# A change to a kernel

A Trainium2 kernel in raw Bass. Each change is traced through the code before it is run; then its result is given, and at the end why.

## The inputs

From the reference program:

~~~python
kernel_name = 'mk_xattn_seq_d2_seqx_r8_2d439c'
~~~

The reference program's inputs, by name, type and shape:

~~~text
x: float32 [8, 56, 256]
ctx_2048: float32 [8, 1500, 256]
mask_BxS2_bf1: bool [8, 1500]
L0_xattn_Wq: float32 [256, 256]
L0_xattn_Wk: float32 [256, 256]
L0_xattn_Wv: float32 [256, 256]
L0_xattn_Wo: float32 [256, 256]
L0_xattn_ln_gamma: float32 [256]
L0_xattn_ln_beta: float32 [256]
L0_xattn_gate: float32 [1]
L1_xattn_ln1_scale: float32 [256]
L1_xattn_ln1_offset: float32 [256]
L1_xattn_wq1: float32 [256, 2048]
L1_xattn_bq1: float32 [2048]
L1_xattn_wk1: float32 [256, 2048]
L1_xattn_bk1: float32 [2048]
L1_xattn_wv1: float32 [256, 2048]
L1_xattn_bv1: float32 [2048]
L1_xattn_wo1: float32 [2048, 256]
L1_xattn_bo1: float32 [256]
L1_xattn_bias_k1: float32 [1, 1, 16, 128]
L1_xattn_bias_v1: float32 [1, 1, 16, 128]
L1_xattn_ln2_scale: float32 [256]
L1_xattn_ln2_offset: float32 [256]
L1_xattn_wq2: float32 [256, 2048]
L1_xattn_bq2: float32 [2048]
L1_xattn_wk2: float32 [256, 2048]
L1_xattn_bk2: float32 [2048]
L1_xattn_wv2: float32 [256, 2048]
L1_xattn_bv2: float32 [2048]
L1_xattn_wo2: float32 [2048, 256]
L1_xattn_bo2: float32 [256]
L1_xattn_bias_k2: float32 [1, 1, 16, 128]
L1_xattn_bias_v2: float32 [1, 1, 16, 128]
L1_xattn_ln_mlp_scale: float32 [256]
L1_xattn_ln_mlp_offset: float32 [256]
L1_xattn_w_fc1: float32 [256, 1024]
L1_xattn_b_fc1: float32 [1024]
L1_xattn_w_fc2: float32 [1024, 256]
L1_xattn_b_fc2: float32 [256]
~~~

## The kernel

This version passes the check below. Parts that the changes do not touch are left out, as marked.

~~~python
from contextlib import ExitStack
import concourse.bass as bass
from concourse import mybir
F32 = mybir.dt.float32
F32R = mybir.dt.float32r
U8 = mybir.dt.uint8
ALU = mybir.AluOpType
ACT = mybir.ActivationFunctionType
AX = mybir.AxisListType
P = 128
B = 8
TQ = 56
D = 256
DH = D // P
S = 1500
H = 16
HD0 = D // H
K = 128
NQ = B * TQ
ROWS = H * TQ
TILES = ROWS // P
GT = B * TILES
CH = -(-S // P)
TAIL = S - (CH - 1) * P
SB = S // 3
GRP = CH // 3
F = 1024
EPS = 1e-5
QC = 2 * TQ
NS = 4
KC = S // CH
UNITS = (TILES + 1) // 2
NU = B * UNITS
GROUPS = [CH // 2 if u < UNITS - 1 else CH // GRP for u in range(UNITS)]
G_AT = [sum(GROUPS[:u]) for u in range(UNITS + 1)]
W = 2 * P
CW = 2 * D + 2
H_EARLY = (TILES - 3) * P // TQ
PAIRS = H // 2
PW = 2 * HD0
QR = 2 * TQ
K3 = 3 * PW + 1
SLOTS = PAIRS
K_AT = {0: (0, 0), 1: (1, 0), 2: (0, 1), 3: (1, 1), 4: (0, 2), 5: (1, 2)}
# ... lines 45 to 51 stand in the diff
GT0 = B * PAIRS
def build(nc, io):
    with ExitStack() as ctx:
        def sb(name, shape, dt=F32):
            return ctx.enter_context(nc.sbuf_tensor(name, shape, dt))
        def sem(name):
            return ctx.enter_context(nc.semaphore(name))
        ps = ctx.enter_context(nc.psum_tensor("ps", [P, 8, 512], F32))
        def at(t, off, *shape):
            n = 1
            for s in shape:
                n *= s
            v = t[:, off:off + n]
            if len(shape) == 2:
                v = v.rearrange("p (a b) -> p a b", b=shape[1])
            if len(shape) == 3:
                v = v.rearrange("p (a b c) -> p a b c", b=shape[1], c=shape[2])
            if len(shape) == 4:
                v = v.rearrange("p (a b c d) -> p a b c d", b=shape[1], c=shape[2], d=shape[3])
            return v
        xt = sb("xt", [P, DH, NQ])
        raw_t = sb("raw_t", [P, DH, S])
        raw = sb("raw", [P, CH, D])
        ct = sb("ct", [P, 2, DH, S], F32R)
        ident = sb("ident", [P, P])
        mean_w = sb("mean_w", [P, P])
        vec = sb("vec", [P, 64])
        gate_t = sb("gate_t", [P, 2])
        kc = sb("kc", [P, 2, 2, H])
        hb = sb("hb", [P, 4, H])
        bn = sb("bn", [P, CH, 6])
        mv = sb("mv", [P, 2, CH])
        mv_row = sb("mv_row", [CH, P])
        mhalf = sb("mhalf", [P, CH])
        with ExitStack() as first:
            def zb(name, shape, dt=F32):
                return first.enter_context(nc.sbuf_tensor(name, shape, dt))
            v3_0 = zb("v3_0", [P, CH * 2 * D + 2], F32R)
            wk_s = zb("wk_s", [P, DH, 2, D], F32R)
            wv_s = zb("wv_s", [P, DH, 2, D], F32R)
            khl = zb("khl", [P, DH, 2, S], F32R)
            k3 = zb("k3", [K3, PAIRS, S], F32R)
            v3_1 = zb("v3_1", [P, CH * 2 * D + 2], F32R)
            v3 = [v3_0, v3_1]
            prob0 = zb("prob0", [P, 2, CH * P])
            pt0 = zb("pt0", [P, CH, 2 * QR], F32R)
            q3 = zb("q3", [K3, PAIRS, QR], F32R)
            kst = zb("kst", [P, 2, 512])
            o_c = zb("o_c", [P, 4, NQ])
            ost = zb("ost", [2 * PW, QR])
            neg0 = zb("neg0", [QR, 2])
            rsum8 = zb("rsum8", [QR, 2, PAIRS])
            rinv8 = zb("rinv8", [QR, 2, PAIRS])
            ra = zb("ra", [QR, 2, 4, TQ])
            sel = zb("sel", [QR, 2, P])
            rowh = zb("rowh", [QR, 2])
            bsel = zb("bsel", [QR, TQ])
            rbc = zb("rbc", [P, 4, TQ])
# ... lines 110 to 150 left out
        mrow = ra[0:B * MC, 0, :, :].rearrange("k g q -> k (g q)")[:, 0:S // MC]
        mask_u8 = rbc[0:B * MC, :, :].rearrange("k g q -> k (g q)").bitcast(U8)[:, 0:S // MC]
# ... lines 153 to 180 left out
        names = (
# ... lines 182 to 189 left out
            "zch", "zcl", "zcv", "zkp", "zks", "zkh", "zkl", "zkv", "zvp", "zvh", "zvl",
            "zs", "zneg", "zexp", "ztr", "zph", "zpl", "zpv", "zoe", "zoc", "zrr", "zra", "zrb", "zre", "zon",
# ... lines 192 to 231 left out
        def qo_head(h):
            v = qo[:, :, :].rearrange("p e (b r) -> p e b r", b=B)
            return v[:, :, :, bass.ds(h * TQ, TQ)]
        def key_weights(i, h):
            e, b, at0 = (1, h % B, HPB * TQ * 2 * (h // B)) if i == 1 else (h // B, h % B, 0)
            at0 = ROWS * b + at0 + 3 * 64
            return qo[:, e, at0:at0 + D]
# ... lines 239 to 254 left out
        MAX_BANK = [7 if u < UNITS - 1 else 5 for u in range(UNITS)]
        def after(b, u, n=1):
# ... lines 257 to 265 left out
        def whole_batches(eng, slot, full, keys, plain):
            slot(0, 0, 0, full)
            def batch(b, n, kind, after):
                for t in range(1, SLOTS):
# ... lines 270 to 277 left out
            batch(6, 0, keys, plain)
            batch(7, 1, plain, None)
        @block.sync
        def _(sp):
# ... lines 282 to 305 left out
            def stack(b, p, fresh):
# ... lines 307 to 314 left out
                sp.dma_start(f(q3[0:K3 - 1, p, :]).rearrange("k (a q) -> k a q", q=TQ), src).then_inc(done, 16)
# ... lines 316 to 408 left out
            sp.wait_ge(s["zpv"], SLOTS * (B - 1))
# ... lines 410 to 414 left out
            for i in (1, 2):
# ... lines 416 to 432 left out
                for first, end, k in ((0, GT - 3, 0), (GT - 3, GT, 1)):
# ... lines 434 to 439 left out
                    for p0 in (0, 32, 64):
# ... lines 441 to 444 left out
                        else:
                            sp.dma_start(pb_f[p0 + H_EARLY:p0 + H, (B - 1) * TQ:NQ], src[H_EARLY:H, B - 1, :])\
# ... lines 447 to 466 left out
        def _(pool):
# ... lines 468 to 490 left out
            def keys(b, n, jc, j, done):
                v = slice(SB * j, SB * (j + 1))
                wait_apart(pool, s["zks"], 6 * b + n + 1)
# ... lines 494 to 499 left out
            def spread(b, n):
                pool.wait_ge(s["zrr"], b + 1)
                if not zero(b):
                    pool.wait_ge(s["zrb"], b)
                pool.tensor_tensor(ra[:, :, :, :],
                                   bsel[:, :].rearrange("k (a g q) -> k a g q", a=1, g=1).to_broadcast([QR, 2, 4, TQ]),
                                   rinv8[:, n, :].rearrange("k (g a o) -> k a g o", a=2, o=1)
                                   .to_broadcast([QR, 2, 4, TQ]), ALU.mult).then_inc(s["zra"], 1)
            def normalise(b):
                wait_apart(pool, s["zre"], b + 1)
                wait_apart(pool, s["zoc"], SLOTS * (b + 1))
                v = o_c[:, :, bass.ds(TQ * b, TQ)]
                pool.tensor_tensor(v, v, rbc[:, :, :], ALU.mult).then_inc(s["zon"], 1)
# ... lines 513 to 520 left out
            def slot(b, t, n, kind):
                if t in K_AT and kind != "plain":
# ... lines 523 to 525 left out
                if t == 2 and not zero(b):
                    spread(b - 1, 1 - n)
# ... lines 528 to 540 left out
                if kind == "plain" and t == 4:
                    pool.wait_ge(s["wo_hi"], 1)
                    low(wo_s[:, 1, :, :], wo_raw, wo_s[:, 0, :, :]).then_inc(s["wo_lo"], 1)
                if kind == "plain" and t in (2, 3, 5):
                    ct_low_next((2, 3, 5).index(t))
                if kind == "plain" and t in (5, 6):
                    weight_low("a", 1, t - 5)
                if kind == "plain" and t == SLOTS - 1:
                    spread(b, n)
# ... lines 550 to 569 left out
            whole_batches(pool, slot, "full", "keys", "plain")
# ... lines 571 to 627 left out
                for n in (0, 1):
                    extra_value(i, n)
                for n in range(2, H):
                    extra_value(i, n)
                    if n + 1 < H:
                        weight_low("o", i, n + 1)
                for n in range(NS - 1):
                    weight_low(*NEXT["o", i], n)
            norm(2)
            for n in range(NS - 1, F // P):
                weight_low("m", 0, n)
        def three(eng, out, w_hi, w_lo, x_hi, x_lo, start, stop):
            eng.matmul(out, w_hi, x_hi, start=start, stop=False, skip_group_check=True)
            eng.matmul(out, w_hi, x_lo, start=False, stop=False, skip_group_check=True)
            return eng.matmul(out, w_lo, x_hi, start=False, stop=stop, skip_group_check=True)
        @block.tensor
        def _(pe):
            drain(pe, 1)
            def turn_stats(b):
                pe.wait_ge(s["std_ready"], 2 * b + 2)
                pe.transpose(ps[0:CH, 7, 256:256 + P], mv[:, 1, :], ident[:, :]).then_inc(s["stat_t"], 1)
            pe.wait_ge(s["w0_lo"], 1)
            pe.wait_ge(s["x_lo"], 1)
            for jc in range(DH):
                for e in range(DH):
                    v = slice(P * jc, P * (jc + 1))
                    mm = three(pe, ps[:, jc, 0:NQ], wq_s[:, 0, e, v], wq_s[:, 1, e, v], xs[:, 0, e, :], xs[:, 1, e, :],
                               e == 0, e == DH - 1)
                mm.then_inc(s["q0"], 1)
                if jc == 0:
                    turn_stats(0)
            for n in (0, 1):
                pe.wait_ge(s["wg"], n + 1)
                for e in range(DH):
                    mm = pe.matmul(ps[:, 2 + n, 0:D], mean_w[:, :], w0[:, 1 + n, e, :], start=e == 0, stop=e == DH - 1)
                mm.then_inc(s["w_mean"], 1)
            pe.wait_ge(s["wz"], 1)
            pe.wait_ge(s["g0_in"], 32)
            for g in range(4):
                for e in range(DH):
                    mm = pe.matmul(ps[:, 4, g:g + 1], wvz[:, e, P * g:P * (g + 1)], V["b0"][:, e:e + 1], start=e == 0,
                                   stop=e == DH - 1)
            mm.then_inc(s["b0_sum"], 1)
            def keys(b, n, jc, j, bank):
                pe.wait_ge(s["zch"], 3 * b + j + 1)
                if zero(b):
                    pe.wait_ge(s["zcv" if j < 2 else "zcl"], (1, 2, 1)[j])
                else:
                    pe.wait_ge(s["zcl"], 3 * b + j - 1)
                v, w = slice(SB * j, SB * (j + 1)), slice(P * jc, P * (jc + 1))
                for e in range(DH):
# ... lines 679 to 685 stand in the diff
                    if V_NEEDS[n] == 3:
# ... lines 687 to 700 stand in the diff
                    pe.wait_ge(s["zexp"], g)
                for j in range(3):
                    mm = pe.matmul(ps[0:QR, j, 0:SB], q3[:, t, :], k3[:, t, SB * j:SB * (j + 1)], start=True, stop=True)
                mm.then_inc(s["zs"], 1)
            def transposes(g, t, k):
                if k == 0:
                    pe.wait_ge(s["zexp"], g + 1)
                if k == 0 and not zero(g):
                    pe.wait_ge(s["zpl"], 3 * g)
                if k == 2:
                    pe.wait_ge(s["zpl"], 3 * g + 1)
                for c in range(GRP * k, GRP * (k + 1)):
                    mm = pe.transpose(ps[:, 3 + k % 2, (c % GRP) * QR:(c % GRP) * QR + QR],
                                      prob0[0:QR, t % 2, c * P:(c + 1) * P], ident[0:QR, 0:QR])
                mm.then_inc(s["ztr"], 1)
            def weighted(b, t, g, n):
                if not isinstance(g, int) or g:
                    pe.wait_ge(s["zoc"], g)
                if t == 0:
                    pe.wait_ge(s["zvh"], 6 * (b + 1))
                    pe.wait_ge(s["zvl"], 6 * (b + 1))
                for c in range(CH):
                    m = P if c < CH - 1 else TAIL
                    if c % GRP == 0:
                        pe.wait_ge(s["zph"], 3 * g + c // GRP + 1)
                        pe.wait_ge(s["zpl"], 3 * g + c // GRP + 1)
                    v = 2 * D * c + 2 * PW * t
                    mm = pe.matmul(ps[0:2 * PW + 2, 7, 0:2 * QR], v3[n][0:m, v:v + 2 * PW + 2], pt0[0:m, c, :],
                                   start=c == 0, stop=c == CH - 1)
                mm.then_inc(s["zpv"], 1)
            def spread(b, bank):
                pe.wait_ge(s["zra"], b + 1)
                for a in (0, 1):
# ... lines 734 to 739 stand in the diff
                if not (kind == "plain" and t == SLOTS - 1):
                    scores(b if t < SLOTS - 1 else b + 1, (t + 1) % SLOTS, g + 1)
                if t or later:
                    transposes(g - 1, (t - 1) % SLOTS, 2)
# ... lines 744 to 750 stand in the diff
                    weighted(b if t else b - 1, (t - 1) % SLOTS, g - 1, n if t else 1 - n)
                transposes(g, t, 0)
                transposes(g, t, 1)
# ... lines 754 to 769 stand in the diff
            pe.wait_ge(s["w0_lo"], 3)
            for n in range(6):
                if n >= 2:
                    pe.wait_ge(s["zks"], n - 1)
                keys(0, n, *K_FIRST[n], (5, 3)[n % 2])
                if n == 1:
                    pe.wait_ge(s["stat_row"], 1)
                    turn_stats(1)
            pe.wait_ge(s["b0_ready"], 1)
            for n in range(6):
                if n >= 2:
                    pe.wait_ge(s["zvl"], n - 1)
                if n == 4:
                    scores(0, 0, 0)
                values(0, n, (6, 4)[n % 2])
            pe.wait_ge(s["zks"], 6)
            pe.wait_ge(s["zvl"], 6)
            whole_batches(pe, slot, "full", "keys", "plain")
            transposes(GT0 - 1, SLOTS - 1, 2)
            weighted(B - 1, SLOTS - 1, GT0 - 1, 1)
            pe.wait_ge(s["wo_hi"], 1)
            pe.wait_ge(s["wo_lo"], 1)
            for g in range(4):
                pe.wait_ge(s["os_hi"], g + 1)
                pe.wait_ge(s["os_lo"], g + 1)
                for e in range(DH):
                    v = slice(P * e, P * (e + 1))
                    mm = three(pe, ps[:, e, 0:NQ], wo_s[:, 0, g, v], wo_s[:, 1, g, v], o_s[:, 0, g, :], o_s[:, 1, g, :],
                               g == 0, g == 3)
            mm.then_inc(s["y_done"], 1)
            def scores(i, b, u, j):
                bc, q = (i - 1) * B + b, q_buf[u]
                for k in (0, 1):
                    v = slice(KC * (2 * j + k), KC * (2 * j + k + 1))
                    out = ps[0:KC, j, W * k:W * (k + 1)]
                    for e in range(DH):
                        if pair(u):
                            mm = three(pe, out, ct[:, 0, e, v], ct[:, 1, e, v], q[:, 0, e, :], q[:, 1, e, :], e == 0,
                                       e == DH - 1)
                        else:
                            pe.matmul(out, ct[:, 0, e, v], q[:, e, :, :].rearrange("p s r -> p (s r)"), start=e == 0,
                                      stop=False, skip_group_check=True)
                            mm = pe.matmul(out[:, 0:P], ct[:, 1, e, v], q[:, e, 0, :], start=False, stop=e == DH - 1,
                                           skip_group_check=True)
                mm.then_inc(s["scores"], 1)
            def all_scores(i, b, u, between):
                n, bc = units(i, b, u), (i - 1) * B + b
                pe.wait_ge(s["q_hi"], n + 1)
                pe.wait_ge(s["q_lo"], n + 1)
                for j in range(CH // 2):
                    pe.wait_ge(s["s_free"], CH // 2 * (n - 1) + j + 1)
                    if u == 0 and j == MAX_BANK[UNITS - 1]:
                        pe.wait_ge(s["m_ready"], n)
                    if u == 0 and j % 2 == 0:
# ... lines 824 to 828 left out
            def turn_max(i, b, u, o_before):
# ... lines 830 to 834 left out
                bank = MAX_BANK[u]
                for k in (0, 1):
                    mm = pe.transpose(ps[:, bank, KC * k:KC * (k + 1)], run[0:KC, P * k:P * (k + 1)], ident[0:KC, 0:KC])
# ... lines 838 to 843 left out
            def turn_output(i, b, u, t):
                bank = 6 + t
                pe.wait_ge(s["o_ready"], tiles(i, b, u) + t + 1)
                for e in range(DH):
                    mm = pe.transpose(ps[:, bank, e * P:(e + 1) * P], o_row[:, e * P:(e + 1) * P], ident[:, :])
                mm.then_inc(s["o_t"], 1)
            def weighted(i, b, u, t, chunks):
                bc, p, bank = (i - 1) * B + b, p_buf[u], 6 + t
                size, last = CH // GROUPS[u], t == (1 if pair(u) else 0)
                rows = slice(P * t, P * (t + 1))
                for c in chunks:
# ... lines 855 to 865 left out
                    pe.matmul(ps[:, bank, 0:D + 2], hi, cx[0:KC, c, 0:D + 2], start=c == 0, stop=False,
                              skip_group_check=True)
                    pe.matmul(ps[:, bank, 0:D], hi, cx[0:KC, c, D + 2:CW], start=False, stop=False,
                              skip_group_check=True)
                    mm = pe.matmul(ps[:, bank, 0:D + 2], lo, cx[0:KC, c, 0:D + 2], start=False, stop=c == CH - 1,
# ... lines 871 to 873 left out
                if CH - 1 in chunks:
# ... lines 875 to 932 left out
            def second_product(kind, i, n):
# ... lines 934 to 939 left out
                for e in range(DH):
                    bank = 3 + e + (2 * (n % 2) if kind == "a" else 0)
                    mm = three(pe, ps[:, bank, 0:NQ], w[:, 0, e * P:e * P + P], w[:, 1, e * P:e * P + P],
# ... lines 943 to 1049 left out
                second_product("m", 0, n)
        @block.scalar
        def _(act):
            drain(act, 1)
            def high(dst, src):
                return act.activation(dst, src, ACT.Copy)
            act.wait_ge(s["wq_in"], 16)
            high(wq_s[:, 0, :, :], w0[:, 0, :, :]).then_inc(s["wq_hi"], 1)
            act.wait_ge(s["x_in"], 16)
            high(xs[:, 0, :, :], xt[:, :, :]).then_inc(s["x_hi"], 1)
            def turn_stats(b):
                act.wait_ge(s["stat_t"], b + 1)
                act.activation(mv_row[:, :], ps[0:CH, 7, 256:256 + P], ACT.Copy).then_inc(s["stat_row"], 1)
                wait_apart(act, s["stat_row"], b + 1)
                act.dma_start(st_d, mv_row[:, :]).then_inc(s["stat_out"], 16)
            def spread_stats(b):
                wait_apart(act, s["stat_out"], 16 * (b + 1))
                dst = rs_first if zero(b) else rs_b
                act.dma_start(dst, st_d.rearrange("c p -> (c p)")[0:S].partition_broadcast(P)).then_inc(s["stat_in"], 16)
            turn_stats(0)
            spread_stats(0)
            for n, dst in enumerate((wk_s, wv_s)):
                act.wait_ge(s["w_centred"], n + 1)
                high(dst[:, :, 0, :], w0[:, 1 + n, :, :]).then_inc(s["w0_hi"], 1)
            for jc in range(DH):
                act.wait_ge(s["q0"], jc + 1)
                act.wait_ge(s["par_ready"], 1)
                for h in (0, 1):
                    act.activation(qn[:, jc, 0, h, :], ps[:, jc, 0:NQ], ACT.Copy, scale=par_s[:, h:h + 1])\
                        .then_inc(s["qn_hi"], 1)
            def ct_high(b, j):
                v = slice(SB * j, SB * (j + 1))
                if zero(b):
                    act.wait_ge(s["at_v" if j < 2 else "at_p"], (1, 2, 1)[j])
                else:
                    act.wait_ge(s["at_p"], 2 * b + 1)
                    act.wait_ge(s["zkp"], 6 * (b - 1) + (6 if isinstance(b, int) and b == 1 else 2 * (j + 1)))
                    act.wait_ge(s["zvp"], 6 * (b - 1) + V_FREES[j])
                high(ct[:, 0, :, v], raw_t[:, :, v]).then_inc(s["zch"], 1)
            def keys(b, n, bank):
                act.wait_ge(s["zkp"], 6 * b + n + 1)
                high(kst[:, n % 2, 0:SB], ps[:, bank, 0:SB]).then_inc(s["zks"], 1)
            def values(b, n, par, bank):
                act.wait_ge(s["zvp"], 6 * b + n + 1)
                dst = v3[par][:, 4 * D * n:4 * D * (n + 1)].rearrange("p (c h k i) -> p c h k i", c=2, h=H, k=2)
                src = ps[:, bank, :].rearrange("p (c h i) -> p c h i", c=2, h=H)
                high(dst[:, :, :, 0, :], src).then_inc(s["zvh"], 1)
            def softmax(n, t, g):
                wait_apart(act, s["zneg"], g + 1)
                act.activation(prob0[0:QR, t % 2, 0:S].rearrange("p (j t) -> p j t", j=3), ps[0:QR, 0:3, 0:SB], ACT.Exp,
                               bias=neg0[:, t % 2:t % 2 + 1], accum_out=rsum8[:, n, t:t + 1]).then_inc(s["zexp"], 1)
            def output(g):
                act.wait_ge(s["zpv"], g + 1)
                act.activation(ost[:, :], ps[0:2 * PW, 7, QR:2 * QR], ACT.Copy).then_inc(s["zoe"], 1)
            def spread(b, bank):
                act.wait_ge(s["zrb"], b + 1)
                if not zero(b):
                    act.wait_ge(s["zon"], b)
                act.activation(rbc[:, :, :], ps[:, bank, 0:4 * TQ].rearrange("p (g q) -> p g q", g=4), ACT.Copy)\
                    .then_inc(s["zre"], 1)
            def high_probs(g, k):
                act.wait_ge(s["ztr"], 3 * g + k + 1)
                high(pt0[:, GRP * k:GRP * (k + 1), 0:QR],
                     ps[:, 3 + k % 2, 0:GRP * QR].rearrange("p (c q) -> p c q", q=QR)).then_inc(s["zph"], 1)
            def ct_high_next(j):
                act.wait_ge(s["rawt_in"], 16 * (B + 1))
                act.wait_ge(s["zkp"], 6 * B)
                act.wait_ge(s["zvp"], 6 * B)
                v = slice(SB * j, SB * (j + 1))
                high(ct[:, 0, :, v], raw_t[:, :, v]).then_inc(s["ct_hi"], 1)
            def weight_high(kind, i, n):
                base, slot = BASE[kind, i], n % NS
                act.wait_ge(s[f"w_in{slot}"], 32 * ((base + n) // NS + 1))
                if base + n >= NS:
                    act.wait_ge(s["m2"], base + n - NS + 1)
                high(w_s[:, 2 * slot, :], w_raw[:, slot, :]).then_inc(s["w_hi"], 1)
# ... lines 1126 to 1138 stand in the diff
                    keys(b + 1, u, 5)
                if kind == "full" and t == 4:
                    spread_stats(b + 2)
                if not (kind == "plain" and t == SLOTS - 1):
                    if t == SLOTS - 1 and later:
                        act.wait_ge(s["zrr"], b)
                    softmax(n if t < SLOTS - 1 else 1 - n, (t + 1) % SLOTS, g + 1)
                if t or later:
# ... lines 1147 to 1152 stand in the diff
                    if t == 6:
                        ct_high(b + 2, 0)
# ... lines 1155 to 1162 stand in the diff
                        act.wait_ge(s[f"k3_in{p}"], 80 * B)
                    high(wo_s[:, 0, :, :], wo_raw).then_inc(s["wo_hi"], 1)
                if kind == "plain" and t in (1, 2, 4):
                    ct_high_next((1, 2, 4).index(t))
                if kind == "plain" and t >= 5:
                    weight_high("a", 1, t - 5)
                if kind == "plain" and t == SLOTS - 1:
                    spread(b, 5)
            act.wait_ge(s["const_dma"], 16 * N_CONST)
            act.activation(gate_t[:, 1:2], gate_t[:, 0:1], ACT.Tanh)
            for j in range(3):
                ct_high(0, j)
            for n in range(6):
                if n >= 2:
                    act.wait_ge(s["zkl" if n % 2 == 0 else "zkv"], n // 2)
                keys(0, n, (5, 3)[n % 2])
                if n == 1:
                    turn_stats(1)
                if n == 3:
                    spread_stats(1)
            for n in range(6):
                if n == 4:
                    act.wait_ge(s["zero0"], 1)
                    softmax(0, 0, 0)
                values(0, n, 0, (6, 4)[n % 2])
            for j in range(3):
                ct_high(1, j)
            act.wait_ge(s["zkl"], 3)
            act.wait_ge(s["zkv"], 3)
            act.wait_ge(s["q3_out"], 16 * 3 * PAIRS)
            whole_batches(act, slot, "full", "keys", "plain")
            high_probs(GT0 - 1, 2)
            output(GT0 - 1)
            act.wait_ge(s["zon"], B)
            for g in range(4):
                act.activation(o_s[:, 0, g, :], o_c[:, g, :], ACT.Identity, bias=bias0[:, g:g + 1]).then_inc(s["os_hi"], 1)
            def q_back(h, done):
                dst = qo_head(h)[:, 0, :, :]
                act.wait_ge(s["m2"], done)
                act.activation(dst, ps[:, 3 + 2 * (h % 2), 0:NQ].rearrange("p (b q) -> p b q", b=B), ACT.Copy,
                               scale=SCALE).then_inc(s["qe_act"], 1)
            def split_ct(i, b, j):
                bc = (i - 1) * B + b
                if j == 0:
                    wait_apart(act, s["rawt_in"], 16 * (B + bc + 1))
                wait_apart(act, s["scores"], CH // 2 * units(i, b, 0) - 4 + 2 * j)
                v = slice(SB * j, SB * (j + 1))
                act.activation(ct[:, 0, :, v], raw_t[:, :, v], ACT.Copy).then_inc(s["ct_hi"], 1)
            def split_cx(i, b, k):
                bc = (i - 1) * B + b
                if k == 0:
                    wait_apart(act, s["raw_in"], 32 * B + 16 * (bc + 1))
                if not zero(b):
                    if k < 2:
                        wait_apart(act, s["pv_group"], parts(i, b, 0) - 2 + k + 1)
                    else:
                        wait_apart(act, s["pv"], tiles(i, b, 0))
                elif i > 1 and k == 0:
                    act.wait_ge(s["pv"], GT)
                v = slice(GRP * k, GRP * (k + 1))
                act.activation(cx[0:KC, v, 0:D], raw[0:KC, v, :], ACT.Copy).then_inc(s["cx_hi"], 1)
            def split_q(i, b, u):
# ... lines 1225 to 1229 left out
                act.activation(dst, src, ACT.Copy).then_inc(s["q_hi"], 1)
            def low_scores(i, b, u, j):
# ... lines 1232 to 1236 left out
                act.activation(dst, src, ACT.Copy).then_inc(s["b_out"], 1)
# ... lines 1238 to 1249 left out
            def high_probs(i, b, u, k):
# ... lines 1251 to 1260 left out
                act.activation(group(p_buf[u][:, 0, :, :], u, k), group(xp, u, k), ACT.Copy).then_inc(s["p_hi"], 1)
            def scale_output(i, b, u, t):
# ... lines 1263 to 1266 left out
                act.activation(o_row[:, :], ps[:, 6 + t, 0:D], ACT.Copy,
                               scale=rinv[:, bass.ds(TILES * b + 2 * u + t, 1)]).then_inc(s["o_ready"], 1)
            def turn_output(i, b, u, t):
                wait_apart(act, s["o_t"], tiles(i, b, u) + t + 1)
                act.activation(qo_tile(TILES * b + 2 * u + t), ps[:, 6 + t, 0:D].rearrange("p (e r) -> p e r", e=DH),
                               ACT.Copy).then_inc(s["o_back"], 1)
            def split_heads(i, n):
# ... lines 1274 to 1279 left out
                act.activation(oh[n % 2][:, 0, :].rearrange("p (e b q) -> p e b q", e=DH, b=B), qo_head(n), ACT.Copy)\
                    .then_inc(s["oh_hi"], 1)
            def attention(i):
# ... lines 1283 to 1288 left out
                def step(b, u, last):
                    end = last and not pair(u)
                    (nb, nu), before = after(b, u), after(b, u, -1)
                    later = after(b, u, 2)
                    if not pair(u) and not end:
                        split_q(i, *later)
# ... lines 1295 to 1306 left out
                    if pair(u) and not (last and not pair(nu)):
                        split_q(i, *later)
# ... lines 1309 to 1354 left out
            def queries(i):
                r = i - 1
                first_split("a", i, 0)
                for n in range(H):
                    if n + 1 < H:
                        first_split("a", i, n + 1)
                    if n == 4:
                        act.wait_ge(s["u_made"], i)
                        act.activation(u_hl[:, 0, :, :], ps[:, 7, 0:DH * H].rearrange("p (e h) -> p e h", e=DH),
                                       ACT.Copy).then_inc(s["u_hi"], 1)
# ... lines 1365 to 1404 left out
        def _(dve):
# ... lines 1406 to 1410 left out
            rows = ident[0:QR, 0:QR].rearrange("p (h q) -> p h q", h=2)
# ... lines 1412 to 1415 left out
            dve.memset(sel[:, :, :], 0.0).then_inc(s["consts"], 1)
            dve.wait_ge(s["consts"], 3)
            for a in (0, 1):
                dve.tensor_copy(sel[:, a, 64 * a:64 * (a + 1)].rearrange("k (h c) -> k h c", h=2),
                                rowh[:, :].rearrange("k (h c) -> k h c", c=1).to_broadcast([QR, 2, PW]))
            dve.tensor_scalar(q3[K3 - 1:K3, :, :], ident[K3 - 1:K3, 0:QR].rearrange("k (o q) -> k o q", o=1)
                              .to_broadcast([1, PAIRS, QR]), 0.0, 1.0, ALU.mult, ALU.add)
# ... lines 1423 to 1466 left out
            dve.wait_ge(s["b0_sum"], 1)
            dve.tensor_copy(bias0[:, :], ps[:, 4, 0:4]).then_inc(s["b0_ready"], 1)
            dve.wait_ge(s["stat_in"], 16)
            dve.wait_ge(s["rawt_in"], 16)
            for j in (0, 1):
                v = slice(SB * j, SB * (j + 1))
                dve.tensor_tensor(raw_t[:, :, v], raw_t[:, :, v], rs_first[:, v].rearrange("p (o t) -> p o t", o=1)
                                  .to_broadcast([P, DH, SB]), ALU.mult).then_inc(s["at_v"], 1)
            for j in (0, 1):
                v = slice(SB * j, SB * (j + 1))
                dve.wait_ge(s["zch"], j + 1)
                low(ct[:, 1, :, v], raw_t[:, :, v], ct[:, 0, :, v]).then_inc(s["zcv"], 1)
            for n in (1, 3, 5):
                jc, j = K_FIRST[n]
                v = slice(SB * j, SB * (j + 1))
                dve.wait_ge(s["zks"], n + 1)
                dve.tensor_copy(khl[:, jc, 0, v], kst[:, 1, 0:SB]).then_inc(s["zkw"], 1)
                dve.wait_ge(s["zkw"], n // 2 + 1)
                low(khl[:, jc, 1, v], kst[:, 1, 0:SB], khl[:, jc, 0, v]).then_inc(s["zkv"], 1)
            dve.wait_ge(s["w0_lo"], 3)
            dve.memset(prob0[:, :, S:CH * P], 0.0).then_inc(s["zero0"], 1)
            dve.wait_ge(s["const_dma"], 16 * N_CONST)
            dve.tensor_tensor(kc[:, :, 0, :], kc[:, :, 0, :], kc[:, :, 1, :], ALU.subtract).then_inc(s["dk_ready"], 1)
            def row_max(t, g):
                dve.wait_ge(s["zs"], g + 1)
                if not isinstance(g, int) or g >= 2:
                    dve.wait_ge(s["zexp"], g - 1)
                dve.tensor_reduce(neg0[:, t % 2:t % 2 + 1], ps[0:QR, 0:3, 0:SB], AX.XY, ALU.max, negate=True)\
                    .then_inc(s["zneg"], 1)
            def values(b, n, par, bank):
                dve.wait_ge(s["zvh"], 6 * b + n + 1)
                dst = v3[par][:, 4 * D * n:4 * D * (n + 1)].rearrange("p (c h k i) -> p c h k i", c=2, h=H, k=2)
                src = ps[:, bank, :].rearrange("p (c h i) -> p c h i", c=2, h=H)
                low(dst[:, :, :, 1, :], src, dst[:, :, :, 0, :]).then_inc(s["zvl"], 1)
            def low_probs(g, k):
                dve.wait_ge(s["zph"], 3 * g + k + 1)
                v = slice(GRP * k, GRP * (k + 1))
                low(pt0[:, v, QR:2 * QR], ps[:, 3 + k % 2, 0:GRP * QR].rearrange("p (c q) -> p c q", q=QR),
                    pt0[:, v, 0:QR]).then_inc(s["zpl"], 1)
            def collapse(b, t, g):
                wait_apart(dve, s["zoe"], g + 1)
                for h in (0, 1):
                    v = slice(TQ * h, TQ * (h + 1))
                    p0 = 64 * (t % 2) + PW * h
                    ins = dve.tensor_tensor(o_c[p0:p0 + PW, t // 2, bass.ds(TQ * b, TQ)], ps[PW * h:PW * (h + 1), 7, v],
                                            ost[PW * h:PW * (h + 1), v], ALU.add)
                ins.then_inc(s["zoc"], 1)
            def reciprocals(b, n):
                dve.wait_ge(s["zexp"], SLOTS * (b + 1))
                dve.reciprocal(rinv8[:, n, :], rsum8[:, n, :]).then_inc(s["zrr"], 1)
# ... lines 1517 to 1529 stand in the diff
                    load_stats(b + 2, 6 * (t - 1), 6 * t)
                if kind == "plain" and t == SLOTS - 1:
                    reciprocals(b, n)
                if t or later:
# ... lines 1534 to 1539 stand in the diff
                values(0, n, 0, (6, 4)[n % 2])
            whole_batches(dve, slot, "full", "keys", "plain")
            low_probs(GT0 - 1, 2)
            collapse(B - 1, SLOTS - 1, GT0 - 1)
            dve.wait_ge(s["b0_ready"], 1)
            for g in range(4):
                dve.wait_ge(s["os_hi"], g + 1)
                dve.scalar_tensor_tensor(out=o_s[:, 1, g, :], in0=o_c[:, g, :], scalar=bias0[:, g:g + 1],
                                         in1=f(o_s[:, 0, g, :]), op0=ALU.add, op1=ALU.subtract).then_inc(s["os_lo"], 1)
            dve.wait_ge(s["y_done"], 1)
            for e in range(DH):
                dve.scalar_tensor_tensor(out=xt[:, e, :], in0=ps[:, e, 0:NQ], scalar=gate_t[:, 1:2],
                                         in1=xt[:, e, :], op0=ALU.mult, op1=ALU.add).then_inc(s["x_ready"], 1)
            def q_back(h, done):
                dve.wait_ge(s["m2"], done)
                dve.tensor_scalar(qo_head(h)[:, 1, :, :],
                                  ps[:, 4 + 2 * (h % 2), 0:NQ].rearrange("p (b q) -> p b q", b=B),
                                  SCALE, None, ALU.mult).then_inc(s["qe_dve"], 1)
            def split_ct(i, b, j):
                v = slice(SB * j, SB * (j + 1))
                wait_apart(dve, s["ct_hi"], 3 * ((i - 1) * B + b) + j + 1)
                dve.tensor_tensor(ct[:, 1, :, v], raw_t[:, :, v], f(ct[:, 0, :, v]), ALU.subtract)\
                    .then_inc(s["ct_lo"], 1)
            def split_cx(i, b):
                wait_apart(dve, s["cx_hi"], 3 * ((i - 1) * B + b) + 3)
                v = slice(2 * GRP, CH)
                dve.tensor_tensor(cx[0:KC, v, D + 2:CW], raw[0:KC, v, :], f(cx[0:KC, v, 0:D]), ALU.subtract)\
                    .then_inc(s["cx_lo"], 1)
            def split_q(i, b, u):
                q, src = q_buf[u], qo_tile(TILES * b + 2 * u, 2 if pair(u) else 1)
                wait_apart(dve, s["q_hi"], units(i, b, u) + 1)
                hi, lo = (q[:, 0, :, :], q[:, 1, :, :]) if pair(u) else (q[:, :, 0, :], q[:, :, 1, :])
                dve.tensor_tensor(lo, src, f(hi), ALU.subtract).then_inc(s["q_lo"], 1)
            def running_max(i, b, u, order=range(CH // 2), between=None):
                n, steps = units(i, b, u), maxima(i, b, u)
                fold = 1 if zero(b) and u == 0 else CH // 2 - 2
                for m, j in enumerate(order):
                    if pair(u):
                        dve.wait_ge(s["scores"], CH // 2 * n + m + 1)
                        src = ps[0:KC, j, :]
                        if m == 0:
                            if not zero(n):
                                dve.wait_ge(s["max_t"], n)
                            dve.tensor_copy(run[0:KC, :], src).then_inc(s["run_step"], 1)
                        elif m <= fold:
                            dve.wait_ge(s["run_step"], steps + m)
                            dve.tensor_tensor(run[0:KC, :], src, run[0:KC, :], ALU.max).then_inc(s["run_step"], 1)
                            if m == fold:
                                dve.wait_ge(s["run_step"], steps + m + 1)
                                dve.tensor_tensor(run[0:KC, 0:W], run[0:KC, 0:W], run[0:KC, W:2 * W], ALU.max)\
                                    .then_inc(s["run_step"], 1)
# ... lines 1591 to 1627 left out
            def shift(i, b, u, between=None):
# ... lines 1629 to 1635 left out
                for k in range(GROUPS[u]):
                    chunks, rows = (2, W) if pair(u) else (GRP, P)
                    x = group(xp, u, k).rearrange("p (c r) -> p c r", r=rows)
                    m = m_b[0:KC, 0:rows].rearrange("p (c r) -> p c r", c=1).to_broadcast([KC, chunks, rows])
# ... lines 1640 to 1677 left out
            def attention(i):
# ... lines 1679 to 1681 left out
                def step(b, u, last):
                    end = last and not pair(u)
                    (nb, nu), before = after(b, u), after(b, u, -1)
                    later = after(b, u, 2)
# ... lines 1686 to 1700 left out
                    def beside_shift(k):
# ... lines 1702 to 1705 left out
                        if k == (2 if pair(nu) else 0) and pair(u) and not (last and u >= UNITS - 2):
                            split_q(i, *later)
                    running_max(i, nb, nu, between=beside_maxima)
                    if not pair(u):
                        split_q(i, *later)
# ... lines 1711 to 1807 left out
            def probs(i, k):
                v = slice(0, NQ) if k == 0 else slice((B - 1) * TQ, NQ)
# ... lines 1810 to 1842 left out
def kernel(**inputs):
# ... lines 1844 to 1890 left out
    io["q3_d"] = nc.dram_tensor("q_scratch", (PAIRS, K3 - 1, 2, B, TQ), F32).ap()
# ... lines 1892 to 1894 left out
    return np.ascontiguousarray(r.results[0]["out_yt"].T).reshape(B, TQ, D)
~~~

## The check

Each version is built for the chip and then run in the instruction-level simulator with its race detector on. The run must end, and the outputs must be finite and agree with the reference within bounds. A version can fail by a data race, a semaphore race, a deadlock, NaN or inf, wrong values, a read of memory that it has not written, or a refusal by the build. The simulator fills memory that was never written with NaN and refuses most reads of bytes that still belong to an earlier tile.

## Change 1, to the kernel above

~~~diff
--- before.py
+++ after.py
@@ -45,7 +45,10 @@
 K_N = {t: n for n, t in enumerate(sorted(K_AT))}
 K_FIRST = [(0, 0), (0, 1), (0, 2), (1, 0), (1, 1), (1, 2)]
 MC = 12
-V_AT = {0: 0, 1: 1, 2: 2, 3: 3, 6: 4, 7: 5}
+V_MID = {6: [(3, 0), (3, 1)], 7: [(4, 1)]}
+V_END = {0: [(0, 0)], 1: [(0, 1)], 2: [(1, 0)], 3: [(1, 1)], 4: [(2, 0)], 5: [(2, 1)], 6: [(4, 0)], 7: [(5, 0), (5, 1)]}
+V_BANK = [6, 6, 6, 6, 5, 6]
+V_SPLIT = {2: 0, 4: 1, 6: 2, 7: 3, 0: 5}
 V_NEEDS = [1, 2, 2, 3, 3, 3]
 V_FREES = [2, 4, 6]
 HPB = P // PW
@@ -679,7 +682,7 @@
                     mm = three(pe, ps[:, bank, 0:SB], wk_s[:, e, 0, w], wk_s[:, e, 1, w], ct[:, 0, e, v], ct[:, 1, e, v],
                                e == 0, e == DH - 1)
                 mm.then_inc(s["zkp"], 1)
-            def values(b, n, bank):
+            def values(b, n, bank, chunks=(0, 1)):
                 pe.wait_ge(s["zch"], 3 * b + V_NEEDS[n])
                 if zero(b):
                     pe.wait_ge(s["zcv"], min(V_NEEDS[n], 2))
@@ -687,14 +690,15 @@
                         pe.wait_ge(s["zcl"], 1)
                 else:
                     pe.wait_ge(s["zcl"], 3 * b + V_NEEDS[n] - 2)
-                for k in (0, 1):
+                for k in chunks:
                     c = 2 * n + k
                     m = P if c < CH - 1 else TAIL
                     v = slice(P * c, P * c + m)
                     for e in range(DH):
                         mm = three(pe, ps[0:m, bank, D * k:D * (k + 1)], ct[:, 0, e, v], ct[:, 1, e, v],
                                    wv_s[:, e, 0, :], wv_s[:, e, 1, :], e == 0, e == DH - 1)
-                mm.then_inc(s["zvp"], 1)
+                if 1 in chunks:
+                    mm.then_inc(s["zvp"], 1)
             def scores(b, t, g):
                 pe.wait_ge(s[f"k3_in{t}"], 80 * (b + 1))
                 if not isinstance(g, int) or g:
@@ -734,6 +738,13 @@
                     mm = pe.matmul(ps[:, bank, 0:4 * TQ], sel[:, a, :], ra[:, a, :, :].rearrange("k g q -> k (g q)"),
                                    start=a == 0, stop=a == 1)
                 mm.then_inc(s["zrb"], 1)
+            def pieces(b, chunks):
+                for u, k in chunks:
+                    if k == 0 and V_BANK[u] == 5:
+                        pe.wait_ge(s["zks"], 6 * (b + 2))
+                    if k == 0 and V_BANK[u] == 6:
+                        pe.wait_ge(s["zvl"], 6 * (b + 1) + (u if u < 5 else 4))
+                    values(b + 1, u, V_BANK[u], (k,))
             def slot(b, t, n, kind):
                 g = SLOTS * b + t
                 later = not zero(b)
@@ -744,7 +755,13 @@
                 if t in K_AT and kind != "plain":
                     u = K_N[t]
                     pe.wait_ge(s["zks"], 6 * (b + 1) + u)
+                    if t == 0:
+                        pe.wait_ge(s["zvl"], 6 * b + 5)
+                    if t == 5 and later:
+                        pe.wait_ge(s["zre"], b)
                     keys(b + 1, u, *K_AT[t], 5)
+                if kind != "plain":
+                    pieces(b, V_MID.get(t, ()))
                 if t or later:
                     if t == 4 and kind == "full":
                         pe.wait_ge(s["stat_row"], b + 3)
@@ -754,16 +771,12 @@
                 if t == 3 and kind == "full":
                     pe.wait_ge(s["zoc"], g)
                     turn_stats(b + 2)
-                if t in V_AT and kind != "plain":
-                    u = V_AT[t]
-                    pe.wait_ge(s["zvl"], 6 * (b + 1) + u)
-                    if t == 6 and later:
-                        pe.wait_ge(s["zre"], b)
-                    values(b + 1, u, 6)
+                if kind != "plain":
+                    pieces(b, V_END[t])
                 if t == 4 and later:
                     if kind != "plain":
-                        pe.wait_ge(s["zvl"], 6 * (b + 1) + 4)
-                    spread(b - 1, 6)
+                        pe.wait_ge(s["zks"], 6 * (b + 1) + 5)
+                    spread(b - 1, 5)
                 if kind == "plain" and t == SLOTS - 1:
                     pe.wait_ge(s["zks"], 6 * B)
                     spread(b, 5)
@@ -1126,13 +1139,15 @@
             def slot(b, t, n, kind):
                 g = SLOTS * b + t
                 later = not zero(b)
-                u_last = V_AT.get((t - 1) % SLOTS)
+                u_last = V_SPLIT.get(t)
+                if t == 5 and later:
+                    spread(b - 1, 5)
                 if t or later:
                     high_probs(g - 1, 2)
                 if u_last is not None and (t or later) and not (kind == "plain" and t):
                     if u_last == 0 and later:
                         act.wait_ge(s["zpv"], SLOTS * b)
-                    values(b + 1 if t else b, u_last, 1 - n if t else n, 6)
+                    values(b + 1 if t else b, u_last, 1 - n if t else n, V_BANK[u_last])
                 if t in K_AT and kind != "plain":
                     u = K_N[t]
                     act.wait_ge(s["zkl"], 6 * (b + 1) + u - 4)
@@ -1147,6 +1162,8 @@
                     output(g - 1)
                 high_probs(g, 0)
                 high_probs(g, 1)
+                if t == SLOTS - 1 and kind != "plain":
+                    values(b + 1, 4, 1 - n, V_BANK[4])
                 if kind == "full":
                     if t == 3:
                         turn_stats(b + 2)
@@ -1155,8 +1172,6 @@
                         ct_high(b + 2, 1)
                     if t == 7:
                         ct_high(b + 2, 2)
-                if t == 5 and later:
-                    spread(b - 1, 6)
                 if kind == "plain" and t == 3:
                     act.wait_ge(s["wo_in"], 16 * 8)
                     for p in range(PAIRS):
@@ -1517,13 +1532,13 @@
             def slot(b, t, n, kind):
                 g = SLOTS * b + t
                 later = not zero(b)
-                u_last = V_AT.get((t - 1) % SLOTS)
+                u_last = V_SPLIT.get(t)
                 if not (kind == "plain" and t == SLOTS - 1):
                     row_max((t + 1) % SLOTS, g + 1)
                 if t or later:
                     low_probs(g - 1, 2)
                 if u_last is not None and (t or later) and not (kind == "plain" and t):
-                    values(b + 1 if t else b, u_last, 1 - n if t else n, 6)
+                    values(b + 1 if t else b, u_last, 1 - n if t else n, V_BANK[u_last])
                 if t == 0 and later:
                     reciprocals(b - 1, 1 - n)
                 if kind == "full" and t in (1, 2):
@@ -1534,6 +1549,8 @@
                     collapse(b if t else b - 1, (t - 1) % SLOTS, g - 1)
                 low_probs(g, 0)
                 low_probs(g, 1)
+                if t == SLOTS - 1 and kind != "plain":
+                    values(b + 1, 4, 1 - n, V_BANK[4])
             for n in range(6):
                 if n == 4:
                     row_max(0, 0)
~~~

### Trace

1. The hunks in order.
- Tables: `V_AT` goes. `V_MID`, `V_END`, `V_BANK`, `V_SPLIT` come. Units 0-3 and 5 use bank 6, unit 4 uses bank 5.
- PE `values` takes `chunks` and increments `zvp` only when chunk 1 is included.
- PE `pieces` is new, with waits on `zks` or `zvl` before the first half of each unit.
- PE slot: `keys` gains `zvl` at t=0 and `zre` at t=5. Mid and end pieces are added, and `spread(b - 1)` moves to bank 5 behind `zks`.
- ACT slot: `spread(b-1, 5)` moves to the start of slot 5, units are taken by `V_SPLIT`, and unit 4 is taken at the end of slot 7.
- DVE slot: the same table, and unit 4 at the end of slot 7.

2. Does each unit get both halves once and in order? Slots 0..7 give (0,0); (0,1); (1,0); (1,1); (2,0); (2,1); then (3,0),(3,1),(4,0); then (4,1),(5,0),(5,1). That is twelve pieces and six `zvp` increments in unit order. ACT takes unit 0 in slot 2, 1 in 4, 2 in 6, 3 and then 4 in slot 7, and 5 in slot 0 of the next batch. DVE matches. The counts `6 * b + n + 1` therefore still name the right unit.

3. Does splitting a unit damage accumulation? Each half is its own group, with `e == 0` as start. The Trainium skill's PSUM page says a first matmul clears the bank's bits, not its data. Half 0 is finished before half 1 starts and nothing accumulates onto it later, so its data stays. Unit 4 covers chunks 8 and 9, both with m=128, so bank 5 is fully written on all 128 rows before it is copied. Unit 5's chunk 11 has m=92. Rows 92-127 of that half keep unit 3's finite data.

4. Bank 6 reuse. (0,0) for b=0 waits for `zvl` 6, which the preamble supplied. At b=3 it waits for 24, meaning that unit 5 of batch 3 has been read by DVE. (1,0) waits for 6(b+1)+1, (2,0) for +2 and (3,0) for +3, each the previous unit's low part. (5,0) waits for +4, which means units 0-3; unit 4 lies in bank 5. DVE waits for `zvh` before reading, so `zvl` also covers ACT's read. Each reuse is ordered.

5. Bank 5 reuse within batch b.
- Keys 0 at t=0 waits for `zvl` 6b+5: units 0-4 of batch b are out, so unit 4's contents have been read by both engines.
- Keys 1..4 wait for `zks` 6(b+1)+u, and ACT is the only reader of key banks.
- `spread(b - 1, 5)` at slot 4 waits for `zks` 6(b+1)+5, so keys 4 has been copied.
- Keys 5 waits for `zre` b, the copy of spread b-1.
- (4,0) in slot 6 waits for `zks` 6(b+2), so keys 5 has been copied.
No bank 5 access in the full batches is open.

6. What about the plain batch, b=7? Spread 6 at slot 4 has no `zks` wait. PE already waited for `zks` 48 before (4,0) in batch 6, and `weighted(7, 0, ...)`, issued in slot 1, waited for `zvl` 48. Both earlier users of bank 5 are therefore finished.
The final `spread(b, 5)` now shares the bank with spread 6, where the old code used bank 6 for one of them. Could it overwrite spread 6 while ACT reads it? It waits for `zra` 8. Pool issues that after `zrr` 8, DVE gives `zrr` 8 after `zexp` 64, and `zexp` 64 comes from ACT's softmax of g=63 in slot 6. ACT issued the spread copy at the start of slot 5. The Trainium skill calls the ACT queue strict FIFO. The old read is therefore ahead of the new write along this chain.

7. Is there a cycle around the moved spread? ACT slot 5 first waits for `zrb` b, from the end of PE slot 4. PE needs `zra` b (pool slot 2, from DVE slot 0) and `zks` for keys 4 (ACT slot 4). The latter needs `zkl` 6(b+1), which is pool's low part of key 2. (2,0) before it needs `zvl` +2, unit 1 in ACT and DVE slot 4. None of these needs ACT slot 5. The `zon` b-1 wait belongs to the preceding batch. Previously the copy also stood behind ACT keys 5, so any pool wait on `zre` is now met with fewer prerequisites.

8. Slots 6 and 7. PE slot 6 issues scores and `transposes(g - 1, ..., 2)`, and then (3,0) waits for unit 2. ACT slot 6 needs only that transpose before `values` unit 2, and unit 2's `zvp` came in PE slot 5. DVE slot 6 needs `zs` from the scores just issued. This resolves. ACT's `ct_high(b + 2, 1)` waits for `zvp` 6(b+1)+4, from (3,1) in the middle of PE slot 6. In slot 7, ACT takes unit 3 early, so (5,0) at the end of PE slot 7 is satisfied. ACT's unit 4 comes before `ct_high(b + 2, 2)`, which needs `zvp` +6 from (5,1). PE's (5,1) needs nothing from unit 4's evacuation. PE slot 0 then waits for `zvl` 6b+5, supplied by ACT and DVE at the end of slot 7. DVE has no wait ahead of it that needs keys 0.

9. Is `ct` overwritten too early? Block 0 holds columns 0-499, chunks 0-3, units 0-1, and `V_FREES[0]` is 2. Block 1 ends at 999, chunk 7, unit 3, and `V_FREES[1]` is 4. Block 2 needs 6. Since `zvp` rises at the second half, these still mean both halves were read.

10. Does `v3` stay protected? Unit 0 of b+1 writes `v3[1 - n]`, last read by batch b-1. The `u_last == 0` wait for `zpv` 8b now runs at t=2 and still precedes the first write. In plain, only t=0 passes the guard, giving unit 5 of batch 7. The unit 4 lines are excluded there, and batch 6 with kind "keys" already did unit 4. At b=0, t=0 `(t or later)` skips unit 5, which the preamble did.

11. `rbc` is written earlier in slot 5 but keeps its `zon` wait. The position of `normalise` in pool's slot is left out. Whether `V_AT` is named in a left-out line cannot be seen, and no printed line names it any more.

12. No fault is found. The riskiest new access is the sharing of bank 5 by keys, spread and unit 4. It is closed by `zvl` 6b+5 at t=0, `zks` +5 before spread, `zre` b before keys 5 and `zks` 6(b+2) before unit 4. The forecast is that the version passes.

Verdict before the run: it passes the check (chance of passing: 85 in 100).

### Result

The version passed the check. It also gave the right result on a Trainium2 chip.

## Why change 1 passed

A near version failed with a data race:

~~~text
PsumBankConflict: PSUM bank conflict (core 0): PE WRITE(ps) and the earlier Activation READ(ps) both use PSUM bank 5, partitions 0-31, and nothing orders them: the earlier instruction is Activation instruction #88 and engine PE is only synchronized with Activation instructions through #86.
Prior Instruction I-18795 : ACT Activation wait:S[zvp]>=11 out=[dt.float32r@v3_1_set+4096:[[6146, 128], [32, 32], [1, 16]]] in=[dt.float32@ps_set+2560:[[4096, 128], [1, 512]], 0, 1, 0] func=ActivationFunctionType.Copy  update:S[zvh]++1
[cut]
~~~

From that version to this one (the hunks that bear on the fault; 6 others are left out):

~~~diff
--- before.py
+++ after.py
@@ -756,4 +756,8 @@
                     u = K_N[t]
                     pe.wait_ge(s["zks"], 6 * (b + 1) + u)
+                    if t == 0:
+                        pe.wait_ge(s["zvl"], 6 * b + 5)
+                    if t == 5 and later:
+                        pe.wait_ge(s["zre"], b)
                     keys(b + 1, u, *K_AT[t], 5)
                 if kind != "plain":
~~~

Bank 5 now carries keys, spread output and value unit 4. It could most easily have broken at slot 0. ACT copies unit 4 at the end of slot 7 with `values(b + 1, 4, 1 - n, V_BANK[4])`, and PE's next bank 5 write is `keys(b + 1, u, *K_AT[t], 5)` in the following slot 0.

`if t == 0:` / `pe.wait_ge(s["zvl"], 6 * b + 5)` keeps this right. DVE's low part waits for `zvh`, so `zvl` covers both engines' reads.

The near version lacks that wait. Its message shows the ACT read with `zvp>=11`, which is 6·1+4+1 (batch 1, unit 4), at `ps_set+2560`, which is 5·512. The PE writer is not named; likely it is key unit 0 for batch 2, in slot 0 of b=1. There its wait before the keys was only `zks` 12, which ACT raised in slot 5, before the unit 4 copy. PE's latest tie to ACT came just earlier, in `transposes(g - 1, (t - 1) % SLOTS, 2)`: `zpl` 22 follows DVE's low part of `high_probs(7, 0)`. In the printed code ACT issues `high_probs(7, 0)`, `high_probs(7, 1)` and then the unit 4 copy, which fits PE being synchronized only through #86 while the read is #88. The added wait there is `zvl` 11.

The deciding rule is the message's: two engines' accesses to one bank and partitions must be ordered. The Trainium skill's PSUM page agrees and calls such a collision a hardware error. The near version on a chip: not run.

The trace in hindsight. Step 5 decided it: "Keys 0 at t=0 waits for `zvl` 6b+5: units 0-4 of batch b are out". The near run confirms that risk.

One phrase in step 5 is false: "ACT is the only reader of key banks". DVE also reads bank 5, through `values(b + 1, 4, 1 - n, V_BANK[4])`. ACT is the sole reader of the key results, and the `zvl` wait covers DVE's read.

Steps 7 and 11 rest partly on pool code left out (`normalise` placement), and step 11 also on unseen uses of `V_AT`. The passing simulator run settles the deadlock doubt of steps 7 and 8 there and the name doubt. The chip run gave the right result.

To carry over. When a PSUM bank gains a new kind of contents, find the next writer after each reader, across the batch boundary too, and check that its wait counts that read rather than an earlier copy on the same engine.
